# State space mixer and channel mixer with layer norms and residuals

A Trainium2 kernel in raw Bass, and a series of changes to it. Each change is traced through the code, then its result is given.

The kernel works through `NT` tiles of 512 rows that alternate between the two batches, so `par` names both the batch and the half of `x` and `x1` that a tile uses. Each engine has its own program: `sp` loads and stores tiles, `pe` runs split-precision matmuls and transposes into eight PSUM banks, `act` evaluates the table functions, and `dve` and `pool` do scans, splits, statistics and sums. `run` gives every engine the same schedule: a prologue `first`, a `step` for each later tile `t` that also finishes the channel mixer of tile `t - 1`, and an epilogue `last`. Semaphores alone order the engines, and every wait inside `step` is a count computed from `t`, `par` and `j`. `cum_carry`, `h_carry` and `x1T_carry` hold one column set per batch from one tile of that batch to its next.

## The inputs

The reference program's inputs, by name, type and shape:

~~~text
L0_attn_x: float32 [2, 4096, 512]
L0_attn_A: float32 [128]
L0_attn_Wb: float32 [512, 128]
L0_attn_bb: float32 [128]
L0_attn_Wc: float32 [128, 512]
L0_attn_bc: float32 [512]
L0_attn_Wd: float32 [512, 512]
L0_attn_bd: float32 [512]
L0_attn_Wdelta: float32 [512, 128]
L0_attn_bdelta: float32 [128]
L0_ffn_W_r: float32 [512, 512]
L0_ffn_W_k: float32 [512, 512]
L0_ffn_W_v: float32 [512, 512]
L0_ffn_mu_r: float32 [512]
L0_ffn_mu_k: float32 [512]
~~~

## The kernel

This version passes the check below.

~~~python
from contextlib import ExitStack
import concourse.bass as bass
from concourse import mybir
ALU = mybir.AluOpType
ACT = mybir.ActivationFunctionType
F32 = mybir.dt.float32
F32R = mybir.dt.float32r
P = 128
TILE = 512
TB = TILE // P
EPS = 1e-5
CLIP = 20.0
SOFTPLUS_MAX = 30.0
def state_space_mixer_and_channel_mixer(nc, x_in, vectors, bc, bd, w_delta, w_b, w_c, w_d, w_r, w_k, w_v, out):
    NB, T, DM = x_in.shape
    DH = w_c.shape[0]
    CH = DM // P
    NT = NB * T // TILE
    assert NB == 2 and DH == P and DM == 512 and NT % 2 == 0
    x_d = x_in.rearrange("b (n p) d -> b p n d", p=P)
    out_d = out.rearrange("b (n p) d -> b p n d", p=P)
    with ExitStack() as ctx:
        def sb(name, shape, dt=F32):
            return ctx.enter_context(nc.sbuf_tensor(name, shape, dt))
        def bank(name):
            return ctx.enter_context(nc.psum_tensor(name, [P, 512], F32))
        def sem(name):
            return ctx.enter_context(nc.semaphore(name))
        wdelta_hi, wdelta_lo = sb("wdelta_hi", [P, CH, DH], F32R), sb("wdelta_lo", [P, CH, DH], F32R)
        wb_hi, wb_lo = sb("wb_hi", [P, CH, DH], F32R), sb("wb_lo", [P, CH, DH], F32R)
        wc_hi, wc_lo = sb("wc_hi", [P, DM], F32R), sb("wc_lo", [P, DM], F32R)
        wd_hi, wd_lo = sb("wd_hi", [P, CH, DM], F32R), sb("wd_lo", [P, CH, DM], F32R)
        wr_hi, wr_lo = sb("wr_hi", [P, CH, DM], F32R), sb("wr_lo", [P, CH, DM], F32R)
        wk_hi, wk_lo = sb("wk_hi", [P, CH, DM], F32R), sb("wk_lo", [P, CH, DM], F32R)
        wv_hi, wv_lo = sb("wv_hi", [P, CH, DM], F32R), sb("wv_lo", [P, CH, DM], F32R)
        bias_rows = sb("bias_rows", [P, DM], F32R)
        ones = sb("ones", [P, P], F32R)
        ident = sb("ident", [P, P])
        vecs = sb("vecs", [P, vectors.shape[1]])
        x = sb("x", [P, 2, TB, DM])
        x1 = sb("x1", [P, 2, TB, DM])
        xn = sb("xn", [P, 2, DM])
        xT_hi, xT_lo = sb("xT_hi", [P, CH, TILE], F32R), sb("xT_lo", [P, CH, TILE], F32R)
        x1n = sb("x1n", [P, TB, DM])
        x1T = sb("x1T", [P, CH, TILE + 1])
        mix_hi, mix_lo = sb("mix_hi", [P, CH, TILE], F32R), sb("mix_lo", [P, CH, TILE], F32R)
        ka_hi, ka_lo = sb("ka_hi", [P, CH, TILE], F32R), sb("ka_lo", [P, CH, TILE], F32R)
        sig = sb("sig", [P, TB, DM])
        work = sb("work", [P, 4, TILE])
        relu = work[:, 0:2, :]
        mixf = work[:, 2:4, :]
        soft = sb("soft", [P, TILE])
        delta = sb("delta", [P, TILE])
        bbar = sb("bbar", [P, TILE])
        cum = sb("cum", [P, TILE + 1])
        h_hi, h_lo = sb("h_hi", [P, TILE], F32R), sb("h_lo", [P, TILE], F32R)
        smalls = sb("smalls", [P, 4 * 2 * 6 + 4 * TB * 5 + 3 * TB + 2 + 2 * NB + NB * CH])
        taken = [0]
        def small(*shape):
            n = 1
            for k in shape:
                n *= k
            part = smalls[:, taken[0]:taken[0] + n]
            taken[0] += n
            names = " ".join("abc"[:len(shape)])
            return part.rearrange(f"p ({names}) -> p {names}", **dict(zip("abc", shape))) if len(shape) > 1 else part
        stats = small(4, 2, 6)
        mv = small(4, TB, 2)
        vare, rstd, nmr = small(4, TB), small(4, TB), small(4, TB)
        mhalf, epsilon, minus1 = small(TB), small(TB), small(TB)
        a_neg, a_tmp = small(1), small(1)
        cum_carry, h_carry = small(NB), small(NB)
        x1T_carry = small(NB, CH)
        A_v, bb_v, bdelta_v = vecs[:, 0:1], vecs[:, 1:2], vecs[:, 2:3]
        mu_r, mu_k = vecs[:, 3:3 + CH], vecs[:, 3 + CH:3 + 2 * CH]
        kr_bank = [bank("kr0"), bank("kr1")]
        av_bank = [bank("av0"), bank("av1")]
        tr_bank = [bank("tr0"), bank("tr1")]
        z_bank, b_bank = bank("zb"), bank("bb")
        s_vec, s_w = sem("vectors_loaded"), [sem(f"weight{i}_loaded") for i in range(9)]
        s_stored = [sem("stored_even"), sem("stored_odd")]
        s_ident, s_const, s_asoft = sem("ident_ready"), sem("constants_ready"), sem("a_softplus")
        s_wsplit, s_whi, s_bias = sem("weights_split"), sem("weight_hi"), sem("bias_rows")
        nmp = [sem(f"ln{i + 1}_mean_rstd") for i in range(4)]
        s_xl = [sem("x_loaded_even"), sem("x_loaded_odd")]
        z_ready, b_ready = sem("z_ready"), sem("b_ready")
        k_ready, att_ready, t1_ready = sem("k_ready"), sem("att_ready"), sem("t1_ready")
        r_ready, t2_ready, v_ready = sem("r_ready"), sem("t2_ready"), sem("v_ready")
        zc_done, e_done, l_done = sem("z_clamped"), sem("exp_done"), sem("log_done")
        delta_done, a_done, cum_done, cumc_done = sem("delta_done"), sem("a_done"), sem("cum_done"), sem("cum_carried")
        c_done, dc_done, g_done, bbar_done = sem("clip_done"), sem("step_done"), sem("decay_done"), sem("bbar_done")
        col0_done, h_done, hhi_done, h_split = sem("cum_col0"), sem("h_done"), sem("h_hi_done"), sem("h_split")
        relu_done, kahi_done, sq_done, ka_split = sem("relu_done"), sem("ka_hi_done"), sem("square_done"), sem("ka_split")
        bn1, mv1, bn2, mv2 = sem("bn1"), sem("mv1"), sem("bn2"), sem("mv2")
        bn3, mv3, bn4, mv4 = sem("bn3"), sem("mv3"), sem("bn4"), sem("mv4")
        rs = [sem(f"ln{i + 1}_rstd") for i in range(4)]
        ve = [sem(f"ln{i + 1}_vare") for i in range(4)]
        nm = [sem(f"ln{i + 1}_scales") for i in range(4)]
        xn_done, xhi_done, xlo_done = sem("xn_done"), sem("xT_hi_done"), sem("xT_lo_done")
        u2_done, x1_done, x1n_done, evac_done = sem("u2_done"), sem("x1_done"), sem("x1n_done"), sem("x1T_done")
        x1c_done = sem("x1T_col0")
        diff_done, mixf_done, mixhi_done, mix_split = sem("diff_done"), sem("mixf_done"), sem("mix_hi_done"), sem("mix_split")
        sig_done, w_done, u4_done, y_done = sem("sig_done"), sem("w_done"), sem("u4_done"), sem("y_done")
        block = ctx.enter_context(nc.Block())
        def run(eng, first, step, last):
            first()
            with eng.Fori(0, (NT - 2) // 2) as i:
                step(2 * i + 1, 1, i, True)
                step(2 * i + 2, 0, i + 1, True)
            step(NT - 1, 1, NT // 2 - 1, False)
            last()
        WEIGHTS = [(w_delta, x1n[:, 0, :]), (w_b, x1n[:, 1, :]), (w_d, x1[:, 0, :, :]), (w_c, x1n[:, 2, :]),
                   (bc, x1n[:, 3, :]), (bd, soft[:, :]), (w_k, x1[:, 1, :, :]), (w_r, sig[:, :, :]), (w_v, work[:, :, :])]
        STAGED = [s for _, s in WEIGHTS]
        SPLITS = [0, 1, 2, 3, 6, 7, 8]
        CONSTANTS = 9
        @block.sync
        def _(sp):
            def load_x(t, par, j):
                sp.dma_start(x[:, par, :, :], x_d[par, :, bass.ds(j * TB, TB), :]).then_inc(s_xl[par], 16)
            def load_weight(n):
                src, dst = WEIGHTS[n]
                sp.dma_start(dst, src).then_inc(s_w[n], 16)
            load_x(0, 0, 0)
            sp.dma_start(vecs[:, :], vectors).then_inc(s_vec, 16)
            for n in range(6):
                load_weight(n)
            load_x(1, 1, 0)
            for n in range(6, 9):
                load_weight(n)
            def step(t, par, j, more):
                if more:
                    sp.wait_ge(x1_done, 4 * t)
                    load_x(t + 1, 1 - par, j + par)
                sp.wait_ge(y_done, 4 * t)
                sp.dma_start(out_d[1 - par, :, bass.ds((j + par - 1) * TB, TB), :], x1[:, 1 - par, :, :]).then_inc(s_stored[1 - par], 16)
            run(sp, lambda: None, step, lambda: None)
            sp.wait_ge(y_done, 4 * NT)
            sp.dma_start(out_d[1, :, (NT // 2 - 1) * TB:NT // 2 * TB, :], x1[:, 1, :, :]).then_inc(s_stored[1], 16)
            sp.wait_ge(s_stored[0], 16 * NT // 2)
            sp.wait_ge(s_stored[1], 16 * NT // 2)
        @block.tensor
        def _(pe):
            def three(dst, pairs, first=True, last=True):
                for n, (a_hi, a_lo, b_hi, b_lo) in enumerate(pairs):
                    pe.matmul(dst, a_hi, b_hi, start=first and n == 0, stop=False)
                    pe.matmul(dst, a_hi, b_lo, start=False, stop=False)
                    mm = pe.matmul(dst, a_lo, b_hi, start=False, stop=last and n == len(pairs) - 1)
                return mm
            def cols(w, c, m):
                return w[:, c, m * P:(m + 1) * P]
            def proj(t):
                pe.wait_ge(xlo_done, 4 * t + 4)
                pe.wait_ge(delta_done, t)
                three(z_bank[:, :], [(wdelta_hi[:, c, :], wdelta_lo[:, c, :], xT_hi[:, c, :], xT_lo[:, c, :])
                                     for c in range(CH)]).then_inc(z_ready, 1)
                pe.wait_ge(bbar_done, t)
                three(b_bank[:, :], [(wb_hi[:, c, :], wb_lo[:, c, :], xT_hi[:, c, :], xT_lo[:, c, :])
                                     for c in range(CH)]).then_inc(b_ready, 1)
            def att(t):
                for tb in range(TB):
                    if tb >= 2:
                        pe.wait_ge(u2_done, 4 * t + tb - 1)
                    dst = av_bank[tb % 2][:, :]
                    pe.matmul(dst, ones[:, :], bias_rows[:, :], start=True, stop=False)
                    three(dst, [(cols(xT_hi, c, tb), cols(xT_lo, c, tb), wd_hi[:, c, :], wd_lo[:, c, :])
                                for c in range(CH)], first=False, last=False)
                    if tb == 0:
                        pe.wait_ge(h_split, t + 1)
                    three(dst, [(h_hi[:, tb * P:(tb + 1) * P], h_lo[:, tb * P:(tb + 1) * P], wc_hi[:, :], wc_lo[:, :])],
                          first=False).then_inc(att_ready, 1)
            def t1(t, tb, after_t2=True):
                pe.wait_ge(xn_done, 4 * t + tb + 1)
                if tb >= 2:
                    pe.wait_ge(xlo_done, 4 * t + tb - 1)
                elif after_t2:
                    pe.wait_ge(evac_done, 4 * (t - 2) + 3 + tb)
                for c in range(CH):
                    mm = pe.transpose(tr_bank[tb % 2][:, c * P:(c + 1) * P], xn[:, tb % 2, c * P:(c + 1) * P], ident[:, :])
                mm.then_inc(t1_ready, 1)
            def t2(t, tb, after_t1):
                pe.wait_ge(x1n_done, 4 * t + tb + 1)
                if tb >= 2:
                    pe.wait_ge(evac_done, 4 * t + tb - 1)
                elif after_t1:
                    pe.wait_ge(xlo_done, 4 * t + 7 + tb)
                else:
                    pe.wait_ge(evac_done, 4 * t - 1 + tb)
                for c in range(CH):
                    mm = pe.transpose(tr_bank[tb % 2][:, c * P:(c + 1) * P], x1n[:, tb, c * P:(c + 1) * P], ident[:, :])
                mm.then_inc(t2_ready, 1)
            def k_product(u):
                pe.wait_ge(mix_split, 8 * u + 4)
                pe.wait_ge(w_done, 4 * u)
                for f in range(CH):
                    if f >= 2:
                        pe.wait_ge(relu_done, 4 * u + f - 1)
                    three(kr_bank[f % 2][:, :], [(cols(wk_hi, c, f), cols(wk_lo, c, f), mix_hi[:, c, :], mix_lo[:, c, :])
                                                 for c in range(CH)]).then_inc(k_ready, 1)
            def r_product(u, tb):
                if tb == 0:
                    pe.wait_ge(mix_split, 8 * u + 8)
                if tb < 2:
                    pe.wait_ge(relu_done, 4 * u + 3 + tb)
                else:
                    pe.wait_ge(sig_done, 4 * u + tb - 1)
                three(kr_bank[tb % 2][:, :], [(cols(mix_hi, c, tb), cols(mix_lo, c, tb), wr_hi[:, c, :], wr_lo[:, c, :])
                                              for c in range(CH)]).then_inc(r_ready, 1)
            def v_product(u, tb, after_att=True):
                if tb == 0:
                    pe.wait_ge(ka_split, 4 * u + 4)
                if tb >= 2:
                    pe.wait_ge(w_done, 4 * u + tb - 1)
                elif after_att:
                    pe.wait_ge(u2_done, 4 * u + 7 + tb)
                three(av_bank[tb % 2][:, :], [(cols(ka_hi, f, tb), cols(ka_lo, f, tb), wv_hi[:, f, :], wv_lo[:, f, :])
                                              for f in range(CH)]).then_inc(v_ready, 1)
            def first():
                pe.wait_ge(s_ident, 2)
                for tb in range(TB):
                    t1(0, tb, after_t2=False)
                pe.wait_ge(s_wsplit, 2)
                proj(0)
                pe.wait_ge(s_wsplit, 5)
                pe.wait_ge(s_const, CONSTANTS)
                att(0)
                for tb in range(TB):
                    t1(1, tb, after_t2=False)
                for tb in range(TB):
                    t2(0, tb, after_t1=True)
                pe.wait_ge(s_wsplit, 8)
            def step(t, par, j, more):
                u = t - 1
                proj(t)
                k_product(u)
                att(t)
                if more:
                    t1(t + 1, 0)
                    t1(t + 1, 1)
                r_product(u, 0)
                if more:
                    t1(t + 1, 2)
                r_product(u, 1)
                if more:
                    t1(t + 1, 3)
                r_product(u, 2)
                t2(t, 0, more)
                t2(t, 1, more)
                r_product(u, 3)
                t2(t, 2, more)
                t2(t, 3, more)
                for tb in range(TB):
                    v_product(u, tb)
            def last():
                u = NT - 1
                k_product(u)
                for tb in range(TB):
                    r_product(u, tb)
                for tb in range(TB):
                    v_product(u, tb, after_att=False)
            run(pe, first, step, last)
        @block.scalar
        def _(act):
            def softplus_exp_log(t):
                act.preload_act_table_set("natural_log_exp_and_others")
                act.wait_ge(zc_done, t + 1)
                nc.scalar.activation(soft[:, :], soft[:, :], ACT.Exp).then_inc(e_done, 1)
                act.wait_ge(e_done, t + 1)
                nc.scalar.activation(soft[:, :], soft[:, :], ACT.Ln, bias=1.0).then_inc(l_done, 1)
            def decay(t):
                act.wait_ge(dc_done, t + 1)
                nc.scalar.activation(soft[:, :], soft[:, :], ACT.Exp).then_inc(g_done, 1)
            def k_square(u, f):
                if f == 0:
                    act.wait_ge(ka_split, 4 * u)
                if f >= 2:
                    act.wait_ge(ka_split, 4 * u + f - 1)
                act.wait_ge(k_ready, 4 * u + f + 1)
                nc.scalar.activation(relu[:, f % 2, :], kr_bank[f % 2][:, :], ACT.Relu).then_inc(relu_done, 1)
                act.wait_ge(relu_done, 4 * u + f + 1)
                nc.scalar.activation(ka_hi[:, f, :], relu[:, f % 2, :], ACT.Square).then_inc(kahi_done, 1)
            def normalise(out_ap, in_ap, kind, tb):
                return nc.scalar.activation(out_ap, in_ap, ACT.Identity, bias=nmr[:, kind, tb:tb + 1],
                                            scale=rstd[:, kind, tb:tb + 1])
            def xn_block(t, tb):
                if tb == 0:
                    act.wait_ge(nm[0], t + 1)
                if tb >= 2:
                    act.wait_ge(t1_ready, 4 * t + tb - 1)
                normalise(xn[:, tb % 2, :], x[:, t_parity[0], tb, :], 0, tb).then_inc(xn_done, 1)
            def xT_hi_block(t, tb):
                act.wait_ge(t1_ready, 4 * t + tb + 1)
                nc.scalar.copy(xT_hi[:, :, tb * P:(tb + 1) * P],
                               tr_bank[tb % 2][:, :].rearrange("p (c k) -> p c k", c=CH)).then_inc(xhi_done, 1)
            def u2_block(t, par, j, tb):
                if tb == 0:
                    act.wait_ge(s_stored[par], 16 * j)
                act.wait_ge(nm[1], 4 * t + tb + 1)
                normalise(x1[:, par, tb, :], av_bank[tb % 2][:, :], 1, tb).then_inc(u2_done, 1)
            def x1n_block(t, par, tb):
                act.wait_ge(nm[2], 4 * t + tb + 1)
                normalise(x1n[:, tb, :], x1[:, par, tb, :], 2, tb).then_inc(x1n_done, 1)
            def sigmoid(u, tb):
                if tb == 0:
                    act.wait_ge(y_done, 4 * u)
                act.wait_ge(r_ready, 4 * u + tb + 1)
                nc.scalar.activation(sig[:, tb, :], kr_bank[tb % 2][:, :], ACT.Sigmoid).then_inc(sig_done, 1)
            def x1T_block(t, par, tb):
                psum = tr_bank[tb % 2][:, :].rearrange("p (c k) -> p c k", c=CH)
                if tb == 0:
                    act.wait_ge(mixf_done, 8 * t)
                    nc.scalar.copy(x1T[:, :, 0], x1T_carry[:, par, :]).then_inc(x1c_done, 1)
                act.wait_ge(t2_ready, 4 * t + tb + 1)
                if tb == TB - 1:
                    nc.scalar.copy(x1T_carry[:, par, :], psum[:, :, P - 1]).then_inc(x1c_done, 1)
                nc.scalar.copy(x1T[:, :, 1 + tb * P:1 + (tb + 1) * P], psum).then_inc(evac_done, 1)
            def u4_block(u, tb):
                act.wait_ge(nm[3], 4 * u + tb + 1)
                normalise(sig[:, tb, :], sig[:, tb, :], 3, tb).then_inc(u4_done, 1)
            t_parity = [0]
            def first():
                act.preload_act_table_set("natural_log_exp_and_others")
                act.wait_ge(s_asoft, 1)
                nc.scalar.activation(a_tmp[:, 0:1], a_tmp[:, 0:1], ACT.Exp).then_inc(s_asoft, 1)
                act.wait_ge(s_asoft, 2)
                nc.scalar.activation(a_tmp[:, 0:1], a_tmp[:, 0:1], ACT.Ln, bias=1.0).then_inc(s_asoft, 1)
                act.wait_ge(s_const, CONSTANTS)
                xn_block(0, 0)
                xn_block(0, 1)
                for tb in range(TB):
                    xT_hi_block(0, tb)
                    if tb < 2:
                        xn_block(0, tb + 2)
                softplus_exp_log(0)
                decay(0)
                t_parity[0] = 1
                xn_block(1, 0)
                xn_block(1, 1)
                u2_block(0, 0, 0, 0)
                u2_block(0, 0, 0, 1)
                x1n_block(0, 0, 0)
                u2_block(0, 0, 0, 2)
                x1n_block(0, 0, 1)
                u2_block(0, 0, 0, 3)
                x1n_block(0, 0, 2)
                x1n_block(0, 0, 3)
                for tb in range(TB):
                    xT_hi_block(1, tb)
                    if tb < 2:
                        xn_block(1, tb + 2)
                for tb in range(TB):
                    x1T_block(0, 0, tb)
            def step(t, par, j, more):
                u = t - 1
                t_parity[0] = 1 - par
                softplus_exp_log(t)
                k_square(u, 0)
                decay(t)
                for f in range(1, CH):
                    k_square(u, f)
                if more:
                    xn_block(t + 1, 0)
                    xn_block(t + 1, 1)
                u2_block(t, par, j, 0)
                u2_block(t, par, j, 1)
                x1n_block(t, par, 0)
                u2_block(t, par, j, 2)
                x1n_block(t, par, 1)
                u2_block(t, par, j, 3)
                x1n_block(t, par, 2)
                if more:
                    xT_hi_block(t + 1, 0)
                    xn_block(t + 1, 2)
                x1n_block(t, par, 3)
                if more:
                    xT_hi_block(t + 1, 1)
                    xn_block(t + 1, 3)
                sigmoid(u, 0)
                if more:
                    xT_hi_block(t + 1, 2)
                sigmoid(u, 1)
                if more:
                    xT_hi_block(t + 1, 3)
                sigmoid(u, 2)
                x1T_block(t, par, 0)
                x1T_block(t, par, 1)
                sigmoid(u, 3)
                x1T_block(t, par, 2)
                x1T_block(t, par, 3)
                for tb in range(TB):
                    u4_block(u, tb)
            def last():
                u = NT - 1
                for f in range(CH):
                    k_square(u, f)
                for tb in range(TB):
                    sigmoid(u, tb)
                for tb in range(TB):
                    u4_block(u, tb)
            run(act, first, step, last)
        @block.vector
        def _(dve):
            v = nc.vector
            def norm_stats(kind, tb, in_ap, bn, done, n):
                v.bn_stats(stats[:, kind, tb % 2, :], in_ap).then_inc(bn, 1)
                dve.drain()
                v.bn_aggr(mv[:, kind, tb, :], stats[:, kind, tb % 2, :]).then_inc(done, 1)
            def ln1_stats(t, par, j):
                dve.wait_ge(s_xl[par], 16 * (j + 1))
                for tb in range(TB):
                    norm_stats(0, tb, x[:, par, tb, :], bn1, mv1, 4 * t + tb)
            def xT_lo_block(t, tb):
                dve.wait_ge(xhi_done, 4 * t + tb + 1)
                ks = slice(tb * P, (tb + 1) * P)
                v.tensor_tensor(xT_lo[:, :, ks], tr_bank[tb % 2][:, :].rearrange("p (c k) -> p c k", c=CH),
                                xT_hi[:, :, ks].bitcast(F32), ALU.subtract).then_inc(xlo_done, 1)
            def softplus_clamp(t):
                dve.wait_ge(z_ready, t + 1)
                v.tensor_scalar(soft[:, :], z_bank[:, :], bdelta_v, SOFTPLUS_MAX, ALU.add, ALU.min).then_inc(zc_done, 1)
            def log_decay(t, par):
                dve.wait_ge(l_done, t + 1)
                v.scalar_tensor_tensor(delta[:, :], z_bank[:, :], bdelta_v, soft[:, :], ALU.add, ALU.max).then_inc(delta_done, 1)
                dve.wait_ge(delta_done, t + 1)
                v.tensor_scalar(soft[:, :], delta[:, :], a_neg[:, 0:1], None, ALU.mult).then_inc(a_done, 1)
                v.tensor_copy(cum[:, 0:1], cum_carry[:, par:par + 1]).then_inc(col0_done, 1)
                dve.wait_ge(a_done, t + 1)
                dve.wait_ge(col0_done, t + 1)
                v.tensor_tensor_scan(cum[:, 1:], soft[:, :], soft[:, :], cum[:, 0:1], ALU.add, ALU.bypass).then_inc(cum_done, 1)
                dve.wait_ge(cum_done, t + 1)
                v.tensor_copy(cum_carry[:, par:par + 1], cum[:, TILE:TILE + 1]).then_inc(cumc_done, 1)
                dve.wait_ge(cumc_done, t + 1)
                v.tensor_scalar(cum[:, :], cum[:, :], -CLIP, CLIP, ALU.max, ALU.min).then_inc(c_done, 1)
                dve.wait_ge(c_done, t + 1)
                v.tensor_tensor(soft[:, :], cum[:, 1:], cum[:, 0:TILE], ALU.subtract).then_inc(dc_done, 1)
                dve.wait_ge(b_ready, t + 1)
                v.scalar_tensor_tensor(bbar[:, :], b_bank[:, :], bb_v, delta[:, :], ALU.add, ALU.mult).then_inc(bbar_done, 1)
            def recurrence(t, par):
                dve.wait_ge(bbar_done, t + 1)
                dve.wait_ge(g_done, t + 1)
                v.tensor_tensor_scan(delta[:, :], bbar[:, :], soft[:, :], h_carry[:, par:par + 1], ALU.add, ALU.mult).then_inc(h_done, 1)
                dve.wait_ge(h_done, t + 1)
                dve.wait_ge(att_ready, 4 * t)
                v.tensor_copy(h_hi[:, :], delta[:, :]).then_inc(hhi_done, 1)
                v.tensor_copy(h_carry[:, par:par + 1], delta[:, TILE - 1:TILE])
                dve.wait_ge(hhi_done, t + 1)
                v.tensor_tensor(h_lo[:, :], delta[:, :], h_hi[:, :].bitcast(F32), ALU.subtract).then_inc(h_split, 1)
            def k_lo(u, f):
                dve.wait_ge(kahi_done, 4 * u + f + 1)
                v.tensor_tensor(relu[:, f % 2, :], relu[:, f % 2, :], relu[:, f % 2, :], ALU.mult).then_inc(sq_done, 1)
                dve.wait_ge(sq_done, 4 * u + f + 1)
                v.tensor_tensor(ka_lo[:, f, :], relu[:, f % 2, :], ka_hi[:, f, :].bitcast(F32), ALU.subtract).then_inc(ka_split, 1)
            def mix(u, for_r, c):
                n = 8 * u + 4 * for_r + c
                mu = (mu_r if for_r else mu_k)[:, c:c + 1]
                dve.wait_ge(diff_done, n + 1)
                f = mixf[:, c % 2, :]
                v.scalar_tensor_tensor(f, f, mu, x1T[:, c, 0:TILE], ALU.mult, ALU.add).then_inc(mixf_done, 1)
                dve.wait_ge(mixf_done, n + 1)
                if c == 0:
                    dve.wait_ge(k_ready if for_r else r_ready, 4 * u + 4 * for_r)
                v.tensor_copy(mix_hi[:, c, :], f).then_inc(mixhi_done, 1)
                dve.wait_ge(mixhi_done, n + 1)
                v.tensor_tensor(mix_lo[:, c, :], f, mix_hi[:, c, :].bitcast(F32), ALU.subtract).then_inc(mix_split, 1)
            def ln2_stats(t, tb):
                dve.wait_ge(att_ready, 4 * t + tb + 1)
                norm_stats(1, tb, av_bank[tb % 2][:, :], bn2, mv2, 4 * t + tb)
            def ln3_stats(t, par, tb):
                dve.wait_ge(x1_done, 4 * t + tb + 1)
                norm_stats(2, tb, x1[:, par, tb, :], bn3, mv3, 4 * t + tb)
            def gate(u, tb):
                dve.wait_ge(sig_done, 4 * u + tb + 1)
                dve.wait_ge(v_ready, 4 * u + tb + 1)
                v.tensor_tensor(sig[:, tb, :], av_bank[tb % 2][:, :], sig[:, tb, :], ALU.mult).then_inc(w_done, 1)
                dve.wait_ge(w_done, 4 * u + tb + 1)
                norm_stats(3, tb, sig[:, tb, :], bn4, mv4, 4 * u + tb)
            def split(n, hi, lo):
                stage = STAGED[n]
                dve.wait_ge(s_w[n], 16)
                v.tensor_copy(hi, stage).then_inc(s_whi, 1)
                dve.wait_ge(s_whi, SPLITS.index(n) + 1)
                v.tensor_tensor(lo, stage, hi.bitcast(F32), ALU.subtract).then_inc(s_wsplit, 1)
            def first():
                v.memset(cum_carry[:, :], 0.0).then_inc(s_const, 1)
                v.memset(h_carry[:, :], 0.0).then_inc(s_const, 1)
                v.memset(x1T_carry[:, :, :], 0.0).then_inc(s_const, 1)
                v.memset(mhalf[:, :], -0.5).then_inc(s_const, 1)
                v.memset(epsilon[:, :], EPS).then_inc(s_const, 1)
                v.memset(minus1[:, :], -1.0).then_inc(s_const, 1)
                v.memset(bbar[:, 0:P], 1.0).then_inc(s_const, 1)
                dve.wait_ge(s_const, 7)
                v.tensor_copy(ones[:, :], bbar[:, 0:P]).then_inc(s_const, 1)
                dve.wait_ge(s_vec, 16)
                v.tensor_scalar(a_tmp[:, 0:1], A_v, SOFTPLUS_MAX, None, ALU.min).then_inc(s_asoft, 1)
                dve.wait_ge(s_asoft, 3)
                v.tensor_scalar(a_neg[:, 0:1], a_tmp[:, 0:1], A_v, -1.0, ALU.max, ALU.mult).then_inc(s_const, 1)
                dve.wait_ge(s_const, CONSTANTS)
                ln1_stats(0, 0, 0)
                split(0, wdelta_hi[:, :, :].rearrange("p c n -> p (c n)"), wdelta_lo[:, :, :].rearrange("p c n -> p (c n)"))
                split(1, wb_hi[:, :, :].rearrange("p c n -> p (c n)"), wb_lo[:, :, :].rearrange("p c n -> p (c n)"))
                for tb in range(TB):
                    xT_lo_block(0, tb)
                split(2, wd_hi[:, :, :], wd_lo[:, :, :])
                split(3, wc_hi[:, :], wc_lo[:, :])
                dve.wait_ge(s_w[4], 16)
                dve.wait_ge(s_w[5], 16)
                b_sum = STAGED[4]
                v.tensor_tensor(b_sum, STAGED[4], STAGED[5], ALU.add).then_inc(s_bias, 1)
                dve.wait_ge(s_bias, 1)
                v.tensor_scalar(b_sum, b_sum, 2.0 / P, None, ALU.mult).then_inc(s_bias, 1)
                dve.wait_ge(s_bias, 2)
                v.tensor_copy(bias_rows[:, :], b_sum).then_inc(s_bias, 1)
                dve.wait_ge(s_bias, 3)
                v.tensor_tensor(bias_rows[P // 2:, :], b_sum[P // 2:, :], bias_rows[P // 2:, :].bitcast(F32),
                                ALU.subtract).then_inc(s_wsplit, 1)
                softplus_clamp(0)
                ln1_stats(1, 1, 0)
                log_decay(0, 0)
                recurrence(0, 0)
                ln2_stats(0, 0)
                ln2_stats(0, 1)
                ln3_stats(0, 0, 0)
                ln2_stats(0, 2)
                ln3_stats(0, 0, 1)
                ln2_stats(0, 3)
                ln3_stats(0, 0, 2)
                ln3_stats(0, 0, 3)
                for tb in range(TB):
                    xT_lo_block(1, tb)
                split(6, wk_hi[:, :, :], wk_lo[:, :, :])
                split(7, wr_hi[:, :, :], wr_lo[:, :, :])
                split(8, wv_hi[:, :, :], wv_lo[:, :, :])
                for c in range(CH):
                    mix(0, 0, c)
            def step(t, par, j, more):
                u = t - 1
                softplus_clamp(t)
                if more:
                    ln1_stats(t + 1, 1 - par, j + par)
                log_decay(t, par)
                k_lo(u, 0)
                recurrence(t, par)
                for f in range(1, CH):
                    k_lo(u, f)
                mix(u, 1, 0)
                ln2_stats(t, 0)
                mix(u, 1, 1)
                ln2_stats(t, 1)
                ln3_stats(t, par, 0)
                mix(u, 1, 2)
                ln2_stats(t, 2)
                ln3_stats(t, par, 1)
                mix(u, 1, 3)
                ln2_stats(t, 3)
                ln3_stats(t, par, 2)
                ln3_stats(t, par, 3)
                if more:
                    for tb in range(TB):
                        xT_lo_block(t + 1, tb)
                mix(t, 0, 0)
                mix(t, 0, 1)
                gate(u, 0)
                mix(t, 0, 2)
                gate(u, 1)
                mix(t, 0, 3)
                gate(u, 2)
                gate(u, 3)
            def last():
                u = NT - 1
                for f in range(CH):
                    k_lo(u, f)
                for c in range(CH):
                    mix(u, 1, c)
                for tb in range(TB):
                    gate(u, tb)
            run(dve, first, step, last)
        @block.gpsimd
        def _(pool):
            g = nc.gpsimd
            def scales(kind, tb, blocks, ready, n_ready, n):
                s = slice(tb, tb + blocks)
                pool.wait_ge(ready, n_ready)
                g.tensor_tensor(vare[:, kind, s], mv[:, kind, s, 1], epsilon[:, 0:blocks], ALU.add).then_inc(ve[kind], 1)
                pool.wait_ge(ve[kind], n + 1)
                g.tensor_tensor(rstd[:, kind, s], vare[:, kind, s], mhalf[:, 0:blocks], ALU.pow).then_inc(rs[kind], 1)
                pool.wait_ge(rs[kind], n + 1)
                g.tensor_tensor(nmr[:, kind, s], mv[:, kind, s, 0], rstd[:, kind, s], ALU.mult).then_inc(nmp[kind], 1)
                pool.wait_ge(nmp[kind], n + 1)
                g.tensor_tensor(nmr[:, kind, s], nmr[:, kind, s], minus1[:, 0:blocks], ALU.mult).then_inc(nm[kind], 1)
            def x1_scales(t, tb):
                scales(1, tb, 1, mv2, 4 * t + tb + 1, 4 * t + tb)
            def x1_add(t, par, tb):
                pool.wait_ge(u2_done, 4 * t + tb + 1)
                g.tensor_tensor(x1[:, par, tb, :], x1[:, par, tb, :], x[:, par, tb, :], ALU.add).then_inc(x1_done, 1)
            def x1n_scales(t, tb):
                scales(2, tb, 1, mv3, 4 * t + tb + 1, 4 * t + tb)
            def y_scales(u, tb):
                scales(3, tb, 1, mv4, 4 * u + tb + 1, 4 * u + tb)
            def y_add(u, par, tb):
                pool.wait_ge(u4_done, 4 * u + tb + 1)
                g.tensor_tensor(x1[:, par, tb, :], x1[:, par, tb, :], sig[:, tb, :], ALU.add).then_inc(y_done, 1)
            def diff(u, for_r, c):
                n = 8 * u + 4 * for_r + c
                if not for_r and c == 0:
                    pool.wait_ge(evac_done, 4 * u + 4)
                    pool.wait_ge(mix_split, 8 * u)
                elif for_r or c >= 2:
                    pool.wait_ge(mix_split, n - 1)
                g.tensor_tensor(mixf[:, c % 2, :], x1T[:, c, 1:], x1T[:, c, 0:TILE], ALU.subtract).then_inc(diff_done, 1)
            def first():
                g.memset(ident[:, :], 0.0).then_inc(s_ident, 1)
                pool.wait_ge(s_ident, 1)
                g.affine_select(out=ident[:, :], in_=ident[:, :], compare_op=ALU.not_equal, fill=1.0, base=0,
                                pattern=[[-1, P]], channel_multiplier=1).then_inc(s_ident, 1)
                pool.wait_ge(s_const, CONSTANTS)
                scales(0, 0, TB, mv1, 4, 0)
                scales(0, 0, TB, mv1, 8, 1)
                x1_scales(0, 0)
                x1_add(0, 0, 0)
                x1_scales(0, 1)
                x1_add(0, 0, 1)
                x1n_scales(0, 0)
                x1_scales(0, 2)
                x1_add(0, 0, 2)
                x1n_scales(0, 1)
                x1_scales(0, 3)
                x1_add(0, 0, 3)
                x1n_scales(0, 2)
                x1n_scales(0, 3)
                pool.wait_ge(s_wsplit, 8)
                for c in range(CH):
                    diff(0, 0, c)
            def step(t, par, j, more):
                u = t - 1
                if more:
                    scales(0, 0, TB, mv1, 4 * t + 8, t + 1)
                diff(u, 1, 0)
                diff(u, 1, 1)
                x1_scales(t, 0)
                x1_add(t, par, 0)
                diff(u, 1, 2)
                x1_scales(t, 1)
                x1_add(t, par, 1)
                x1n_scales(t, 0)
                diff(u, 1, 3)
                x1_scales(t, 2)
                x1_add(t, par, 2)
                x1n_scales(t, 1)
                x1_scales(t, 3)
                x1_add(t, par, 3)
                x1n_scales(t, 2)
                x1n_scales(t, 3)
                for c in range(CH):
                    diff(t, 0, c)
                for tb in range(TB):
                    y_scales(u, tb)
                    y_add(u, 1 - par, tb)
            def last():
                u = NT - 1
                for c in range(CH):
                    diff(u, 1, c)
                for tb in range(TB):
                    y_scales(u, tb)
                    y_add(u, 1, tb)
            run(pool, first, step, last)
def kernel(**inputs):
    import numpy as _np
    import concourse.bacc as _bacc
    from concourse import mybir as _mybir
    from concourse.bass_utils import run_bass_kernel_spmd as _run
    a = {n.split("_", 2)[2]: _np.asarray(v) for n, v in inputs.items()}
    n_chunks = a["mu_r"].shape[0] // 128
    def chunked(w):
        return w.reshape(w.shape[0] // 128, 128, w.shape[1]).transpose(1, 0, 2)
    def rows(b):
        return _np.broadcast_to(b[None, :], (128, b.shape[0]))
    vectors = _np.concatenate([a["A"][:, None], a["bb"][:, None], a["bdelta"][:, None],
                               a["mu_r"].reshape(n_chunks, 128).T, a["mu_k"].reshape(n_chunks, 128).T], axis=1)
    arrays = {
        "x": a["x"], "vectors": vectors, "bc": rows(a["bc"]), "bd": rows(a["bd"]),
        "w_delta": chunked(a["Wdelta"]).reshape(128, -1), "w_b": chunked(a["Wb"]).reshape(128, -1),
        "w_c": a["Wc"], "w_d": chunked(a["Wd"]),
        "w_r": chunked(a["W_r"].T), "w_k": chunked(a["W_k"].T), "w_v": chunked(a["W_v"].T),
    }
    arrays = {k: _np.ascontiguousarray(v) for k, v in arrays.items()}
    nc = _bacc.Bacc("TRN2", target_bir_lowering=False, num_devices=1)
    args = {k: nc.dram_tensor(f"in_{k}_dram", v.shape, _mybir.dt.from_np(v.dtype), kind="ExternalInput").ap()
            for k, v in arrays.items()}
    out = nc.dram_tensor("out_dram", a["x"].shape, _mybir.dt.float32, kind="ExternalOutput").ap()
    state_space_mixer_and_channel_mixer(nc, args["x"], args["vectors"], args["bc"], args["bd"], args["w_delta"], args["w_b"],
                                        args["w_c"], args["w_d"], args["w_r"], args["w_k"], args["w_v"], out)
    r = _run(nc, [{f"in_{k}_dram": v for k, v in arrays.items()}], core_ids=[0])
    return r.results[0]["out_dram"]
~~~

## The check

Each version is built for the chip and then run in the instruction-level simulator with its race detector on. The run must end, and the outputs must be finite and agree with the reference within bounds. A version can fail by a data race (a PSUM bank conflict among them), a semaphore race, a deadlock, NaN or inf, wrong values, a read of memory that it has not written, or a refusal by the build. The simulator fills memory that was never written with NaN and refuses most reads of bytes that still belong to an earlier tile.

## Change 1, to the kernel above

~~~diff
--- before.py
+++ after.py
@@ -17,8 +17,8 @@
     CH = DM // P
     NT = NB * T // TILE
     assert NB == 2 and DH == P and DM == 512 and NT % 2 == 0
-    x_d = x_in.rearrange("b (n p) d -> b p n d", p=P)
-    out_d = out.rearrange("b (n p) d -> b p n d", p=P)
+    x_d = x_in.rearrange("b (n p) d -> p (b n) d", p=P)
+    out_d = out.rearrange("b (n p) d -> p (b n) d", p=P)
     with ExitStack() as ctx:
         def sb(name, shape, dt=F32):
             return ctx.enter_context(nc.sbuf_tensor(name, shape, dt))
@@ -116,27 +116,28 @@
         CONSTANTS = 9
         @block.sync
         def _(sp):
-            def load_x(t, par, j):
-                sp.dma_start(x[:, par, :, :], x_d[par, :, bass.ds(j * TB, TB), :]).then_inc(s_xl[par], 16)
+            def load_x(par, block):
+                sp.dma_start(x[:, par, :, :], x_d[:, bass.ds(block + par * T // P, TB), :]).then_inc(s_xl[par], 16)
             def load_weight(n):
                 src, dst = WEIGHTS[n]
                 sp.dma_start(dst, src).then_inc(s_w[n], 16)
-            load_x(0, 0, 0)
+            load_x(0, 0)
             sp.dma_start(vecs[:, :], vectors).then_inc(s_vec, 16)
             for n in range(6):
                 load_weight(n)
-            load_x(1, 1, 0)
+            load_x(1, 0)
             for n in range(6, 9):
                 load_weight(n)
             def step(t, par, j, more):
                 if more:
                     sp.wait_ge(x1_done, 4 * t)
-                    load_x(t + 1, 1 - par, j + par)
+                    load_x(1 - par, (j + par) * TB)
                 sp.wait_ge(y_done, 4 * t)
-                sp.dma_start(out_d[1 - par, :, bass.ds((j + par - 1) * TB, TB), :], x1[:, 1 - par, :, :]).then_inc(s_stored[1 - par], 16)
+                sp.dma_start(out_d[:, bass.ds((j + par - 1) * TB + (1 - par) * T // P, TB), :],
+                             x1[:, 1 - par, :, :]).then_inc(s_stored[1 - par], 16)
             run(sp, lambda: None, step, lambda: None)
             sp.wait_ge(y_done, 4 * NT)
-            sp.dma_start(out_d[1, :, (NT // 2 - 1) * TB:NT // 2 * TB, :], x1[:, 1, :, :]).then_inc(s_stored[1], 16)
+            sp.dma_start(out_d[:, NT * TB - TB:NT * TB, :], x1[:, 1, :, :]).then_inc(s_stored[1], 16)
             sp.wait_ge(s_stored[0], 16 * NT // 2)
             sp.wait_ge(s_stored[1], 16 * NT // 2)
         @block.tensor
~~~

The DRAM views `x_d` and `out_d` now merge batch and row block into one dimension, and `load_x` and the stores select the batch by a block offset. Two things are to be checked: whether each load and store addresses the same rows as before for every `par` and `j`, and whether `(b n)` can be merged into one evenly stepped dimension that contains each `bass.ds` slice.

`step` passes `load_x(1 - par, (j + par) * TB)`, and `load_x` adds `par * T // P` of its own argument: 0 for batch 0, `T // P` for batch 1. The earlier slice was batch `1 - par`, blocks from `(j + par) * TB`, which is the same set of rows. The store adds `(1 - par) * T // P` to `(j + par - 1) * TB`: 0 at `par` 1, where batch 0 is written, and `T // P` at `par` 0. `NT * TB` equals `2 * T // P`, so the last store covers the final four blocks of batch 1.

In `x_in` the dimension `n` has `T // P` entries of stride `P * DM`, which spans `T * DM`, exactly the stride of `b`. `(b n)` is therefore one dimension of even step. The highest load starts at `(NT // 2 - 1) * TB + T // P` and ends at `NT * TB`, the dimension's length.

Each transfer still has shape 128 by 4 by 512, the waits on `x1_done` and `y_done` are the same lines, and the increments of 16 go to the same semaphores, so both views move the same data in the same order.

Verdict: it passes the check.

Result: the version passed the check.

## Change 2, on top of change 1

~~~diff
--- before.py
+++ after.py
@@ -104,9 +104,11 @@
         block = ctx.enter_context(nc.Block())
         def run(eng, first, step, last):
             first()
-            with eng.Fori(0, (NT - 2) // 2) as i:
+            step(1, 1, 0, True)
+            with eng.Fori(1, NT // 2 - 1) as i:
+                step(2 * i, 0, i, True)
                 step(2 * i + 1, 1, i, True)
-                step(2 * i + 2, 0, i + 1, True)
+            step(NT - 2, 0, NT // 2 - 1, True)
             step(NT - 1, 1, NT // 2 - 1, False)
             last()
         WEIGHTS = [(w_delta, x1n[:, 0, :]), (w_b, x1n[:, 1, :]), (w_d, x1[:, 0, :, :]), (w_c, x1n[:, 2, :]),
~~~

`run` now issues `step(1, ...)` and `step(NT - 2, ...)` outside the `Fori`, whose body runs the even step before the odd one. Two things are to be checked: whether each `t` from 1 to `NT - 1` runs once, in order, with its `par` and `j`, and whether the `out_d` slice offset, now formed from `j = i` at `par` 0, stays valid for every `i`.

The version it starts from runs `step(2 * i + 1, 1, i, True)` and `step(2 * i + 2, 0, i + 1, True)`, so an odd `t` has `par` 1 and an even `t` has `par` 0, both with `j = t // 2`. Now `step(1, 1, 0, True)` comes first. The body then runs `2 * i` and `2 * i + 1` for `i` from 1 to `NT // 2 - 2`, which is `t` from 2 to `NT - 3`. `NT - 2` and `NT - 1` follow, both with `j` equal to `NT // 2 - 1`. With `NT` at least 6, every `t` from 1 appears once, in order, with its `par` and `j`, and `run` does this for all five engines.

At `par` 0 the store offset is `(i - 1) * TB + T // P`. The loop starts at 1, so the offset goes from `T // P` up to `T // P + (NT // 2 - 3) * TB`, inside batch 1. The peeled `step(NT - 2, ...)` writes the next four blocks and the final store the last four.

`s_stored[0]` and `s_stored[1]` each receive `NT // 2` stores, matching the closing waits of `16 * NT // 2`.

Verdict: it passes the check.

Result: the version passed the check.

## Change 3, to the kernel above

~~~diff
--- before.py
+++ after.py
@@ -104,9 +104,11 @@
         block = ctx.enter_context(nc.Block())
         def run(eng, first, step, last):
             first()
-            with eng.Fori(0, (NT - 2) // 2) as i:
+            step(1, 1, 0, True)
+            with eng.Fori(1, NT // 2 - 1) as i:
+                step(2 * i, 0, i, True)
                 step(2 * i + 1, 1, i, True)
-                step(2 * i + 2, 0, i + 1, True)
+            step(NT - 2, 0, NT // 2 - 1, True)
             step(NT - 1, 1, NT // 2 - 1, False)
             last()
         WEIGHTS = [(w_delta, x1n[:, 0, :]), (w_b, x1n[:, 1, :]), (w_d, x1[:, 0, :, :]), (w_c, x1n[:, 2, :]),
~~~

`run` now peels one step before the `Fori` and one after it, and the loop body runs the even step before the odd one. Two things are to be checked: whether the offset `(j + par - 1) * TB` into `out_d` is valid for the build and at run time with `j = i` and `par` 0, and whether every `t` keeps its order, `par` and `j`.

The store in `step` slices `out_d[1 - par, :, bass.ds((j + par - 1) * TB, TB), :]`. With `par` 0 and `j = i` the offset is `(i - 1) * TB`. `Fori(1, NT // 2 - 1)` gives `i` the constant range 1 to `NT // 2 - 2`, so the offset starts at 0 and reaches `(NT // 2 - 3) * TB`. Batch 1 has `T // P`, that is `NT // 2 * TB`, blocks, so no slice leaves it. At `par` 1 the offset is `i * TB` in batch 0. The largest load in the body, `(i + 1) * TB`, ends at `NT // 2 * TB`.

With `NT` at least 6, the peeled `step(1, 1, 0, True)` supplies `t` 1, the body supplies the pairs 2, 3 up to `NT - 4`, `NT - 3`, and the two closing calls supply `NT - 2` and `NT - 1`. Odd `t` has `par` 1, even `t` has `par` 0, and `j` is `t // 2` in all of them.

`u2_block` waits for `16 * j` on `s_stored[par]` and `ln1_stats` for `16 * (j + par + 1)` on `s_xl[1 - par]`. With these values of `j` both counts name the transfers of the right tile, so the synchronisation holds.

Verdict: it passes the check.

Result: the version passed the check.
